# A change to a kernel

A Trainium2 kernel in raw Bass. Each change is traced through the code before it is run; then its result is given, and at the end why.

## The inputs

The reference program's inputs, by name, type and shape:

~~~text
L0_attn_x: float32 [4, 1024, 128]
L0_attn_conv_w: float32 [3, 128]
L0_attn_W_bc: float32 [128, 32]
L0_attn_b_bc: float32 [32]
L0_attn_W_dt: float32 [128, 8]
L0_attn_b_dt: float32 [8]
L0_attn_W_dtp: float32 [8, 128]
L0_attn_b_dtp: float32 [128]
L0_attn_A_log: float32 [128, 16]
L0_attn_Dcoeff: float32 [128]
L0_ffn_w_gate: float32 [352, 128]
L0_ffn_w_up: float32 [352, 128]
L0_ffn_w_down: float32 [128, 352]
~~~

## The kernel

This version passes the check below. Parts that the changes do not touch are left out, as marked.

~~~python
import concourse.bass as bass
from concourse import mybir
from contextlib import ExitStack
fp32 = mybir.dt.float32
bf16 = mybir.dt.bfloat16
u16 = mybir.dt.uint16
ALU = mybir.AluOpType
ACT = mybir.ActivationFunctionType
AX = mybir.AxisListType
BATCH, LENGTH, D = 4, 1024, 128
N = 16
RANK = 8
INNER = 352
UNIT = 512
UNITS = BATCH * LENGTH // UNIT
TILES = UNIT // 128
STATES = 4
E = 128 // STATES
QUADS = D // E
SETS = N // STATES
GROUPS = SETS * QUADS
# ... lines 22 to 24 left out
PAIRS = GROUPS // 2
SET_PAIRS = QUADS // 2
# ... lines 27 to 33 left out
PRODUCTS = 2 * SET_PAIRS
# ... lines 35 to 37 left out
SQUARE_SCALE = 2.0 ** 11 / 2.14
MAGIC_LOW, MAGIC_HIGH = 1.03125 * 2.0 ** 22, 7.0 * 2.0 ** 22
TIE_DOWN = 1.0 - 2.0 ** -23
CODE_SCALE = TIE_DOWN * TIE_DOWN
# ... lines 42 to 51 stand in the diff
    "dve h quant": {0: (1, False), 1: (4, False), 2: (5, True), 5: (8, False)}, "pool x norm": 3, "pool xq": 8,
# ... lines 53 to 60 stand in the diff
    return NEAR if f.first == UNITS - 2 else AT
def prep_places(u):
# ... lines 63 to 69 stand in the diff
    return t.rearrange("p (b a) -> p b a", a=1).broadcast_to([t.shape[0], t.shape[1], BLOCK])
class Unit:
    def __init__(self, first):
        self.first = first
    def at(self, each, more=0):
        return self.first * each + more
    def nth(self, each, more=0):
        return self.first // 2 * each + more
    def beyond(self, n):
        return self.first >= n
# ... lines 80 to 89 left out
        self.engine, self.semaphore, self.per_unit = engine, semaphore, per_unit
# ... lines 91 to 97 left out
def over(t, n):
    return t.rearrange("p (a t) -> p a t", a=1).broadcast_to([t.shape[0], n, t.shape[1]])
def build(nc, x, conv_w, w_bc, b_bc, w_dt, b_dt, w_dtp, b_dtp, a_log, dcoeff, w_gate, w_up, w_down, out):
# ... lines 101 to 104 left out
    with ctx:
        ctx.enter_context(nc.allow_non_contiguous_dma(reason="small weights by column; one row of x per unit"))
        def sb(name, shape, dt=fp32):
            return ctx.enter_context(nc.sbuf_tensor(name, shape, dt))
        def pb(name, shape):
            return ctx.enter_context(nc.psum_tensor(name, shape, fp32))
        def sem(name):
            return ctx.enter_context(nc.semaphore(name))
        ident = sb("ident", [128, 128])
        gather = sb("gather", [128, E])
        wbc = sb("wbc", [128, 2 * N])
        wbc_rep = sb("wbc_rep", [128, 2, SETS, 128])
        bbc_rep = sb("bbc_rep", [128, 2, SETS])
        bdt = sb("bdt", [RANK, 1])
        bdtp = sb("bdtp", [D, 1])
        wz = sb("wz", [D, D])
# ... lines 121 to 126 stand in the diff
        taps = sb("taps", [128, 3])
        dskip = sb("dskip", [128, 1])
        dskip1 = sb("dskip1", [128, 1])
        tap_diag = sb("tap_diag", [128, 3, 128])
        skip_diag = sb("skip_diag", [128, 128])
# ... lines 132 to 137 stand in the diff
        down_t = sb("down_t", [128, 3, D])
        x_tok = [sb(f"x_tok{h}", [128, TILES, D]) for h in range(2)]
        x_feat = [sb(f"x_feat{h}", [128, UNIT + 2]) for h in range(2)]
        u_feat = [sb(f"u_feat{h}", [128, UNIT]) for h in range(2)]
        tanh_c = sb("tanh_c", [128, UNIT])
        half_taps = sb("half_taps", [128, 3])
        dtx = sb("dtx", [128, 2, UNIT])
        dt_rep = [sb(f"dt_rep{h}", [128, QUADS, 2, UNIT]) for h in range(2)]
        c_rep = [sb(f"c_rep{h}", [128, SETS, UNIT]) for h in range(2)]
        db = [sb(f"db{j}", [128, QUADS, UNIT]) for j in range(DB)]
        states = [sb("states0", [128, GROUPS, UNIT]), sb("states1", [128, ODD_STATES, UNIT])]
        product = sb("product", [128, PRODUCTS, 2, UNIT])
        conv_0 = product[:, 0, 0, :]
        wdt_t, wdtp = (states[1][0:RANK, 3, i * D:(i + 1) * D] for i in range(2))
        r_feat = sb("r_feat", [128, UNIT])
        norm_bufs = [(sb(f"var{n}", [128, TILES]), sb(f"var_eps{n}", [128, TILES]), sb(f"rstd{n}", [128, TILES]))
                     for n in range(2)]
        x1 = [sb(f"x1_{h}", [128, TILES, D]) for h in range(X1)]
        xq = sb("xq", [128, TILES, D])
        xq_t = sb("xq_t", [128, UNIT])
        hidden = sb("hidden", [128, TILES, INNER])
        hq = sb("hq", [128, TILES, INNER])
        hq_t = sb("hq_t", [128, 3, UNIT])
# ... lines 161 to 178 left out
        wraw, wquant = flat(hidden[:])[:, 0:WCOLS], flat(hq[:])[:, 0:WCOLS]
# ... lines 180 to 198 left out
        ps_prep = pb("ps_prep", [128, UNIT])
# ... lines 200 to 216 left out
        last_states = [states[1][:], dt_rep[0][:].rearrange("p c i t -> p (c i) t"), c_rep[0][:]]
        def groups(s, k, n):
            if s.first < UNITS - 1:
                t = states[s.first % 2]
                k %= t.shape[1]
                return t[:, k:k + n, :]
            for t in last_states:
                if k < t.shape[1]:
                    return t[:, k:k + n, :]
                k -= t.shape[1]
# ... lines 227 to 232 left out
        vec_in = sem("vec_in")
# ... lines 234 to 254 left out
        prep_mm = sem("prep_mm")
        prep_evac = sem("prep_evac")
        tanh_done = sem("tanh_done")
        u_done = sem("u_done")
        dt_out = sem("dt_out")
        dt_done = sem("dt_done")
# ... lines 261 to 266 stand in the diff
        product_done = sem("product_done")
        sum_done = sem("sum_done")
        res_done = sem("res_done")
        gate_order = sem("gate_order")
# ... lines 271 to 310 left out
        last_product = sem("last_product")
# ... lines 312 to 323 left out
        def _(sp):
            def load(a, o):
                unit = a.at(1)
                if a.beyond(2):
                    sp.wait_ge(prep_mm, a.at(PREP_MM, 1 - 2 * PREP_MM))
                sp.dma_start(x_tok[o][:], x_tiles[bass.ds(unit, 1)].rearrange("a p q d -> (a p) q d"))\
                  .then_inc(x_in[o], 16)
            def load_halo(a, o):
                row = a.at(UNIT, -1 if o else UNIT)
                if a.beyond(2):
                    sp.wait_ge(sum_done, a.at(SETS, 1 - 2 * SETS))
                halo = x_feat[1][:, 0:1] if o else x_feat[0][:, UNIT + 1:UNIT + 2]
                sp.dma_start(halo, x_rows[:, bass.ds(row, 1)]).then_inc(halo_in[o], 16)
            load(Unit(0), 0)
            sp.dma_start(taps[:], conv_w.rearrange("k d -> d k")).then_inc(taps_in, 16)
# ... lines 339 to 341 left out
                (bdt[:], b_dt.rearrange("(p a) -> p a", a=1)),
                (bdtp[:], b_dtp.rearrange("(p a) -> p a", a=1)),
            ):
                sp.dma_start(dst, src).then_inc(z_in, 16)
# ... lines 346 to 351 stand in the diff
                sp.dma_start(wraw[:, i * 3 * D:(i * 3 + 2) * D].rearrange("p (j d) -> p j d", d=D),
                             w[0:2 * 128, :].rearrange("(j p) d -> p j d", p=128)).then_inc(w_in, 16)
                start, rows = CHUNKS[2]
                sp.dma_start(wraw[0:rows, (i * 3 + 2) * D:(i * 3 + 3) * D],
                             w[start:start + rows, :]).then_inc(w_in, 16)
            sp.dma_start(wraw[:, 6 * D:6 * D + INNER], w_down).then_inc(w_in, 16)
            load(Unit(1), 1)
            load_halo(Unit(1), 1)
            def replicate(a, o, quarters=range(QUADS)):
                sp.wait_ge(dt_out, a.at(1, 1))
                sp.wait_ge(dtx_done, a.at(1, 1))
# ... lines 363 to 368 stand in the diff
                sp.dma_start(out_tiles[bass.ds(unit, 1)].rearrange("a p q d -> (a p) q d"),
                             y_out[o][:].rearrange("p (q d) -> p q d", d=D)).then_inc(stored[o], 16)
            def step(b, a, s, f, g, h, p):
                if b is not None:
# ... lines 373 to 378 stand in the diff
                    store(h, 1 - p)
            replicate(Unit(0), 0, (0, 2, 3))
            def tail(f, g, h, p):
                store(h, p)
                for i in range(2):
                    if i:
                        store(g, 1 - p)
                    sp.wait_ge(last_y, i + 1)
                    sp.dma_start(out_tiles[bass.ds(f.at(1), 1)].rearrange("a p q d -> (a p) q d")[:, 2 * i:2 * i + 2],
# ... lines 388 to 390 left out
            for o in range(2):
                sp.wait_ge(stored[o], 16 * (UNITS // 2 + o))
        @block.scalar
        def _(act):
            channels = a_log.rearrange("(c a e) k -> c a e k", c=QUADS, a=1)
            for c in range(QUADS):
                act.dma_start(alog[:, c, :], channels[c].broadcast_to([STATES, E, N])).then_inc(alog_in, 16)
# ... lines 398 to 403 left out
            def decay(s, k, p):
                m, c = k // QUADS, k % QUADS
                if m == 0:
                    act.wait_ge(dt_in[c], s.at(16 * STATES, 16 * STATES))
# ... lines 408 to 412 left out
            def head(a):
                act.wait_ge(prep_mm, 1)
                nc.scalar.activation(x_feat[0][:, 1:UNIT + 1], ps_prep[:], ACT.Copy).then_inc(prep_evac, PREP_EVAC)
# ... lines 416 to 421 left out
                for n in range(STATES):
# ... lines 423 to 427 left out
                act.wait_ge(prep_mm, PREP_MM)
                nc.scalar.activation(dtx[:, 0, :], ps_prep[:], ACT.Softplus, bias=bz[:]).then_inc(dt_out, 1)
                act.wait_ge(dtx_done, 1)
                act.wait_ge(dt_out, 1)
                for n in range(STATES):
                    act.dma_start(dt_rep[0][n * E:(n + 1) * E, 1], dtx[E:2 * E]).then_inc(dt_in[1], 16)
# ... lines 434 to 436 left out
                act.wait_ge(scan_ready, 1 + STATES)
# ... lines 438 to 441 left out
            def c_of_first(m):
                act.wait_ge(head_c, m + 1)
                nc.scalar.activation(c_rep[0][:, m, :], ps_y[:], ACT.Identity,
                                     bias=bbc_rep[:, 1, m:m + 1]).then_inc(head_c_done, 1)
            def setup_weights(slot):
# ... lines 447 to 451 left out
                if slot == 10:
                    act.wait_ge(wt_ready, 3)
                    for j, (_, rows) in enumerate(CHUNKS):
                        nc.scalar.activation(down_t[0:rows, j, :], ps_f1[0:rows, j * D:(j + 1) * D], ACT.Copy,
                                             scale=CODE_SCALE / HIDDEN_SCALE).then_inc(wt_taken, 1)
            def x_of(a, o):
                act.wait_ge(prep_mm, a.at(PREP_MM, 1))
                if a.beyond(2):
                    act.wait_ge(sum_done, a.at(SETS, 1 - 2 * SETS))
                nc.scalar.activation(x_feat[o][:, 1:UNIT + 1], ps_prep[:], ACT.Copy).then_inc(prep_evac, 1)
            def u_of(a, o):
                act.wait_ge(prep_mm, a.at(PREP_MM, 2))
                if a.beyond(2):
                    act.wait_ge(b_mm, a.at(SETS, -SETS))
                nc.scalar.activation(u_feat[o][:], ps_prep[:], ACT.Silu).then_inc(u_done, 1)
            def dt_of(a):
                act.wait_ge(dtx_done, a.at(1))
                for c in range(QUADS):
                    act.wait_ge(dt_in[c], a.at(16 * STATES))
# ... lines 471 to 482 stand in the diff
                    act.wait_ge(h_norm_done, f.at(1))
                nc.scalar.activation(hidden[:, i, :], gate_bank(f, i)[:, 0:INNER], ACT.Silu).then_inc(silu_done, 1)
            def window(b, o, f):
                tables(SILU)
# ... lines 487 to 498 left out
            def variance(u, n, tile, out=None):
                if u.beyond(1):
# ... lines 501 to 505 left out
            def rstd_of(u, n):
                var, log_var, rstd = norm_bufs[n]
                act.wait_ge(var_done[n], u.at(1, 1))
                nc.scalar.activation(log_var[:], var[:], ACT.Ln, bias=eps[:, 0:1]).then_inc(ln_done[n], 1)
# ... lines 510 to 513 left out
            def gate(f, slot):
                if slot == AT["act r"]:
                    act.wait_ge(sum_done, f.at(SETS, SETS))
                    nc.scalar.activation(r_feat[:], ps_y[:], ACT.Copy).then_inc(res_done, 1)
                if slot == AT["act xq"]:
# ... lines 519 to 541 left out
            def down(h, o, slot, bank, rstd_here=False, out=None):
                for j in range(len(CHUNKS)):
                    if slot == AT["act hq"] + j:
# ... lines 545 to 547 left out
                if slot == AT["act variance"]:
                    act.wait_ge(down_mm, h.at(4, 4))
                    variance(h, 1, lambda i: bank[:, i * D:(i + 1) * D], out)
# ... lines 551 to 554 left out
            def normalised(h, o, tile, n=1, uses=0):
                act.wait_ge(rstd_done[n], h.at(1, 1 + uses))
                if h.beyond(2):
# ... lines 558 to 562 left out
            def step(b, a, s, f, g, h, p):
                first = not s.beyond(1)
                for k in range(GROUPS):
# ... lines 566 to 568 left out
                    if first:
# ... lines 570 to 573 left out
                        if k == FIRST["act window"]:
                            window(a, 1 - p, None)
# ... lines 576 to 578 left out
                    if f is not None and k == AT["act r variance"]:
                        act.wait_ge(gate_mm, f.at(2 + TILES, 1))
                        variance(f, 0, r_tile)
                        rstd_of(f, 0)
                    if f is not None and k == AT["act x square"]:
                        square_x(f, qx.norm)
                    if g is not None and k == AT["act h square"]:
# ... lines 586 to 595 stand in the diff
                        x_of(b, p)
                    if a is not None and k == AT["act window"]:
                        window(b, p, f)
            def tail(f, g, h, p):
# ... lines 600 to 623 left out
                def finish(n):
                    var, log_var, rstd = (t[:, 2 * n:2 * n + 2] for t in norm_bufs[0])
                    act.wait_ge(last_var, 2 * n + 2)
                    nc.scalar.activation(log_var, var, ACT.Ln, bias=eps[:, 0:1]).then_inc(last_ln, 1)
# ... lines 628 to 638 left out
                act.wait_ge(sum_done, f.at(SETS, SETS))
# ... lines 640 to 648 left out
                for i in range(TILES):
                    last = nc.scalar.activation(x1[f.first % X1][:, i, :], r_of_last(i), ACT.Copy,
# ... lines 651 to 661 left out
                down(g, 1 - p, AT["act hq"], ps_b)
                down(h, p, AT["act variance"], ps_prep, True, xq)
                down(g, 1 - p, AT["act hq"] + 1, ps_b)
                square(2)
                square(3)
                down(g, 1 - p, AT["act hq"] + 2, ps_b)
                evacuate(0)
                down(h, p, AT["act y"], ps_prep)
# ... lines 670 to 674 left out
                down(g, 1 - p, AT["act variance"], ps_b, True)
# ... lines 676 to 683 left out
        def _(pool):
# ... lines 685 to 689 left out
            nc.gpsimd.memset(eps[:], EPS).then_inc(masks, 1)
            pool.wait_ge(masks, 4)
            order_x, order_h = Order(pool, x_code_order, POOL_CODES), Order(pool, h_code_order, POOL_CODES)
            def times_c(s, j, p):
# ... lines 694 to 701 stand in the diff
                                        over(c_rep[p][:, j // SET_PAIRS, :], 2), ALU.mult).then_inc(product_done, 1)
            def norm_of(f):
                var, var_eps, rstd = norm_bufs[0]
                pool.wait_ge(var_done[0], f.at(1, 1))
                nc.gpsimd.tensor_tensor(var_eps[:], var[:], eps[:], ALU.add).then_inc(norm_order, 1)
                pool.wait_ge(norm_order, 1)
                nc.gpsimd.tensor_tensor(rstd[:], var_eps[:], power[:], ALU.pow).then_inc(rstd_done[0], 1)
            def code_sum(order, u, b, width, magic_done):
                order.unit(u)
                pool.wait_ge(magic_done, u.at(1, 1))
                order.mark(nc.gpsimd.tensor_tensor(b.norm[:, 0:width], b.norm[:, 0:width], b.magic[:, 0:width], ALU.add))
# ... lines 713 to 716 left out
            def gate(f, slot):
                if slot == AT["pool x norm"]:
                    pool.wait_ge(x_inv_done, f.at(1, 1))
                    nc.gpsimd.tensor_tensor(blocked(qx.norm[:]), blocked(flat(x1[f.first % X1][:])),
                                            spread_out(qx.inv[:, 0:TILES * D // BLOCK]), ALU.mult).then_inc(x_norm_done, 1)
                if slot == AT["pool xq"]:
# ... lines 723 to 725 left out
                    if f.beyond(1):
                        pool.wait_ge(gate_mm, f.at(2 + TILES, 2 - 2 - TILES))
                    nc.gpsimd.tensor_tensor(blocked(flat(xq[:])), blocked(qx.magic[:, 0:TILES * D]),
                                            spread_out(qx.scale[:, 0:TILES * D // BLOCK]), ALU.mult).then_inc(xq_done, 1)
            def quant(g, slot):
                if slot == AT["pool h norm"]:
                    pool.wait_ge(h_inv_done, g.at(1, 1))
                    nc.gpsimd.tensor_tensor(blocked(qh.norm[:]), blocked(flat(hidden[:])),
                                            spread_out(qh.inv[:]), ALU.mult).then_inc(h_norm_done, 1)
# ... lines 735 to 738 left out
                if slot == AT["pool hq"]:
                    order_h.need()
                    if g.beyond(1):
                        pool.wait_ge(down_mm, g.at(4, -1))
                    nc.gpsimd.tensor_tensor(blocked(flat(hq[:])), blocked(qh.magic[:]),
                                            spread_out(qh.scale[:]), ALU.mult).then_inc(hq_done, 1)
# ... lines 745 to 756 left out
            def tail(f, g, h, p):
                def normalise(i):
                    pool.wait_ge(last_inv, i)
                    nc.gpsimd.tensor_tensor(blocked(last_q[i].norm), blocked(hidden[:, i, :]),
                                            spread_out(last_q[i].inv), ALU.mult).then_inc(last_norm, 1)
                def code(i):
# ... lines 763 to 769 left out
                    nc.gpsimd.tensor_tensor(blocked(tail_hq[:, i]), blocked(q.magic), spread_out(q.scale),
                                            ALU.mult).then_inc(last_hq, 1)
# ... lines 772 to 782 left out
            def head():
                norm, magic = qh.norm[:, 0:WCOLS], qh.magic[:, 0:WCOLS]
                pool.wait_ge(w_magic_done, 1)
                nc.gpsimd.tensor_tensor(norm, norm, magic, ALU.add).then_inc(w_code_order, 1)
# ... lines 787 to 789 left out
                nc.gpsimd.tensor_tensor(blocked(wquant), blocked(norm), spread_out(qh.scale[:, 0:WCOLS // BLOCK]),
                                        ALU.mult).then_inc(wq_ready, 1)
# ... lines 792 to 794 left out
        def _(dve):
# ... lines 796 to 802 left out
            setup.mark(nc.vector.memset(x_feat[1][:, UNIT + 1:UNIT + 2], 0.0))
# ... lines 804 to 809 left out
            nc.vector.tensor_scalar(half_taps[:], taps[:], 0.5, None, ALU.mult).then_inc(conv_order, 1)
            nc.vector.tensor_scalar(center[:], ident[:], 1.0 / D, None, ALU.subtract)
            nc.vector.tensor_reduce(out=gather[:], in_=ident[:].rearrange("p (n e) -> p e n", n=STATES),
                                    axis=AX.X, op=ALU.add)
            dve.wait_ge(conv_order, 1)
            dve.wait_ge(prep_evac, PREP_EVAC)
            nc.vector.tensor_scalar(conv_0, x_feat[0][:, 1:UNIT + 1], half_taps[:, 1:2], None,
                                    ALU.mult).then_inc(conv_order, 1)
            dve.wait_ge(conv_order, 2)
            nc.vector.scalar_tensor_tensor(out=conv_0, in0=x_feat[0][:, 0:UNIT], scalar=half_taps[:, 0:1], in1=conv_0,
                                           op0=ALU.mult, op1=ALU.add).then_inc(conv_order, 1)
            dve.wait_ge(conv_order, 3)
            dve.wait_ge(halo_in[0], 16)
            nc.vector.scalar_tensor_tensor(out=conv_0, in0=x_feat[0][:, 2:UNIT + 2], scalar=half_taps[:, 2:3], in1=conv_0,
                                           op0=ALU.mult, op1=ALU.add).then_inc(conv_done, 1)
            dve.wait_ge(z_weights, 1)
            nc.vector.tensor_copy(wz[:], ps_f1[:, 0:D]).then_inc(z_ready, 1)
            nc.vector.tensor_tensor(bz[:], ps_f1[:, D:D + 1], bdtp[:], ALU.add).then_inc(z_ready, 1)
            dve.wait_ge(conv_done, 1)
# ... lines 829 to 835 stand in the diff
                                                 bbc[rows].rearrange("p (q n) -> p n q", n=STATES)[:, n]))
            for i in range(2):
                nc.vector.tensor_copy(
                    wbc_rep[:, i].rearrange("p m (n e) -> p (m n) e", n=STATES),
                    wbc[:, i * N:(i + 1) * N].rearrange("p (n a) -> p n a", a=1).broadcast_to([128, N, E]))
            setup.mark(nc.vector.tensor_scalar(dskip1[:], dskip[:], 1.0, None, ALU.add))
            setup.need()
            nc.vector.tensor_scalar(skip_diag[:], ident[:], dskip1[:], None, ALU.mult).then_inc(selectors, 1)
# ... lines 844 to 847 left out
            def quant_op(n, src, dst, b, width, twice=1.0):
# ... lines 849 to 860 left out
                if n == 1 and wide:
                    return nc.vector.tensor_scalar(b.scale[:].rearrange("p (a r) -> p a r", r=ROW), b.amax[:, :, 0:ROW],
                                                   1.0 / (6.0 * TIE_DOWN), 1e-12 * twice, ALU.mult, ALU.max)
                if n == 1 and b.square is not None:
                    return nc.vector.tensor_scalar(b.scale.rearrange("p (a r) -> p a r", a=TAIL_ROWS), b.amax,
                                                   1.0 / (6.0 * TIE_DOWN), 1e-12 * twice, ALU.mult, ALU.max)
                if n == 1:
                    return nc.vector.tensor_scalar(b.scale[:, 0:blocks], amax[:, 0:blocks], 1.0 / (6.0 * TIE_DOWN),
                                                   1e-12 * twice, ALU.mult, ALU.max)
                if n == 2:
                    return nc.vector.reciprocal(b.inv[:, 0:blocks], b.scale[:, 0:blocks])
                if n == 3:
                    return nc.vector.tensor_tensor(blocked(norm), blocked(src), spread_out(b.inv[:, 0:blocks]),
                                                   ALU.mult)
# ... lines 875 to 877 left out
                if n == 5:
                    return nc.vector.tensor_scalar(magic, magic, 1.0, MAGIC, ALU.max, ALU.mult)
# ... lines 880 to 889 left out
            def head():
                dve.wait_ge(dt_out, 1)
                nc.vector.tensor_tensor(dtx[:, 1, :], dtx[:, 0, :], x_feat[0][:, 1:UNIT + 1], ALU.mult).then_inc(dtx_done, 1)
# ... lines 893 to 903 left out
            def half_times_b(part):
                cs = slice(2 * part, 2 * part + 2)
                dve.wait_ge(b_mm, 1)
                for c in range(QUADS)[cs]:
                    dve.wait_ge(dt_in[c], 16 * STATES)
                nc.vector.scalar_tensor_tensor(
                    out=db[0][:, cs], in0=over(ps_b[:], 2), scalar=bbc_rep[:, 0, 0:1], in1=dt_rep[0][:, cs, 1, :],
                    op0=ALU.add, op1=ALU.mult).then_inc(db_done if part else db_half, 1)
            def times_b(s, m, p):
                dve.wait_ge(b_mm, s.at(SETS, m + 1))
                if m == 0:
                    for c in range(QUADS):
                        dve.wait_ge(dt_in[c], s.at(16 * STATES, 16 * STATES))
                if s.beyond(1) or m >= DB:
                    dve.wait_ge(scan_done, s.at(GROUPS, QUADS * (m - DB + 1)))
                nc.vector.scalar_tensor_tensor(
                    out=db[m % DB][:], in0=over(ps_b[:], QUADS), scalar=bbc_rep[:, 0, m:m + 1], in1=dt_rep[p][:, :, 1, :],
                    op0=ALU.add, op1=ALU.mult).then_inc(db_done, 1)
            def scan(s, k, p):
                ring = states[p].shape[1]
                if s.first == UNITS - 1 and k >= ring:
                    if k == ring + 2 * QUADS:
                        dve.wait_ge(product_done, s.at(PAIRS))
                elif p == 1 and k >= ring:
                    dve.wait_ge(product_done, s.at(PAIRS, (k - ring) // 2 + 1))
                elif s.beyond(2):
                    dve.wait_ge(product_done, s.at(PAIRS, (k - ring - GROUPS) // 2 + 1))
# ... lines 931 to 933 left out
                else:
                    dve.wait_ge(db_done, s.at(SETS, k // QUADS + 1))
                nc.vector.tensor_tensor_scan(
# ... lines 937 to 939 left out
                    op0=ALU.mult, op1=ALU.add).then_inc(scan_done, 1)
            def dtx_of(a, o):
                dve.wait_ge(dt_done, a.at(1))
                for c in range(QUADS):
                    dve.wait_ge(dt_in[c], a.at(16 * STATES))
                nc.vector.tensor_tensor(dtx[:, 1, :], ps_prep[:], x_feat[o][:, 1:UNIT + 1],
                                        ALU.mult).then_inc(dtx_done, 1)
            def gate(f, slot, early):
                src = flat(x1[f.first % X1][:])
                for n in [n for n, place in AT["dve x quant"].items() if place == (slot, early)]:
                    if n == 0:
                        order_g.unit(f)
                        dve.wait_ge(x1_done, f.at(1, 1))
                        if f.beyond(1):
                            dve.wait_ge(xq_done, f.at(1))
                    elif n == 5:
                        dve.wait_ge(x_square_done, f.at(1, 1))
                        if f.beyond(1):
# ... lines 958 to 963 left out
                    elif n == 5:
# ... lines 965 to 968 left out
                for i in [i for i, place in enumerate(places(f)["dve tiles"]) if place == slot and not early]:
                    dve.wait_ge(silu_done, f.at(TILES, i + 1))
                    dve.wait_ge(up_mm, f.at(TILES, i + 1))
                    nc.vector.tensor_tensor(hidden[:, i, :], hidden[:, i, :], up_bank(f, i)[:, 0:INNER],
                                            ALU.mult).then_inc(hidden_done, 1)
            def quant(g, slot, early):
                for n in [n for n, place in AT["dve h quant"].items() if place == (slot, early)]:
# ... lines 976 to 978 left out
                    elif n == 5:
# ... lines 980 to 982 left out
                    if n == 1 and g.beyond(1):
# ... lines 984 to 987 left out
                    elif n == 5:
                        last.then_inc(h_magic_done, 1)
                        assert order_q.n == DVE_QUANT, order_q.n
                    else:
                        order_q.mark(last)
# ... lines 993 to 1004 stand in the diff
                    if k == 2 and first:
                        half_times_b(1)
                    if k == 4 and first:
                        times_b(s, 1, p)
                    for m, slot in enumerate(AT["dve db"]):
# ... lines 1010 to 1023 left out
                    if a is not None and k == prep_places(a)["dve dtx"]:
                        dtx_of(a, 1 - p)
            def tail(f, g, h, p):
# ... lines 1027 to 1042 left out
                def norm_of_x():
# ... lines 1044 to 1052 left out
                    nc.vector.tensor_tensor(blocked(last_x_norm[:]), blocked(last_r_twin[:]), spread_out(x_inv),
                                            ALU.mult).then_inc(x_norm_done, 1)
# ... lines 1055 to 1059 left out
                def codes_of_x():
# ... lines 1061 to 1077 left out
                    nc.vector.tensor_tensor(blocked(flat(xq[:])), blocked(last_x_norm[:]), spread_out(x_scale),
                                            ALU.mult).then_inc(xq_done, 1)
                def held(i):
                    return last_q[i].norm if i in in_bank else hidden[:, i, :]
                def hidden_of_last(i):
                    dve.wait_ge(last_silu, i + 1)
                    dve.wait_ge(last_up_mm, i + 1)
                    nc.vector.tensor_tensor(held(i), hidden[:, i, :], last_up[i][:, 0:INNER],
                                            ALU.mult).then_inc(last_hidden, 1)
# ... lines 1087 to 1136 left out
        def _(pe):
            pe.wait_ge(masks, 2)
            def head(a):
# ... lines 1140 to 1142 left out
                last.then_inc(prep_mm, 1)
# ... lines 1144 to 1146 left out
                pe.wait_ge(prep_evac, PREP_EVAC)
                pe.wait_ge(z_ready, 2)
                pe.wait_ge(u_done, 1)
                nc.tensor.matmul(ps_prep[:], wz[:], u_feat[0][:], start=True, stop=True).then_inc(prep_mm, PREP_MM - 1)
# ... lines 1151 to 1154 left out
            def c_of_first(m):
                if m:
                    pe.wait_ge(head_c_done, m)
                nc.tensor.matmul(ps_y[:], wbc_rep[:, 1, m], u_feat[0][:], start=True, stop=True).then_inc(head_c, 1)
            def setup_weights(slot):
# ... lines 1160 to 1168 left out
                if slot == 9:
                    pe.wait_ge(wt_taken, 1)
                    for j, (start, rows) in enumerate(CHUNKS):
# ... lines 1172 to 1175 left out
            def sum_states(s, m, p):
                if m == 0 and s.beyond(1):
                    pe.wait_ge(res_done, s.at(1))
                elif m == 0:
                    pe.wait_ge(head_c_done, SETS)
                pe.wait_ge(product_done, s.at(PAIRS, (m + 1) * SET_PAIRS))
                if m == 0:
                    for c in range(QUADS):
                        nc.tensor.matmul(ps_y[c * E:(c + 1) * E, :], skip_diag[:, c * E:(c + 1) * E],
                                         x_feat[p][:, 1:UNIT + 1], start=True, stop=False)
                for c in range(QUADS):
                    last = nc.tensor.matmul(ps_y[c * E:(c + 1) * E, :], gather[:],
                                            product[:, (m * SET_PAIRS + c // 2) % PRODUCTS, c % 2, :],
                                            start=False, stop=(m == SETS - 1))
                last.then_inc(sum_done, 1)
            def prep(a, o, slot):
                at = prep_places(a)
                if slot == at["pe x"]:
                    pe.wait_ge(x_in[o], a.nth(16, 16))
                    pe.wait_ge(prep_evac, a.at(PREP_EVAC))
                    if not a.beyond(2):
                        pe.wait_ge(dt_out, 1)
                    for i in range(TILES):
                        last = nc.tensor.transpose(ps_prep[:, i * 128:(i + 1) * 128], x_tok[o][:, i, :], ident[:])
                    last.then_inc(prep_mm, 1)
                if slot in at["pe conv"]:
                    i = at["pe conv"].index(slot)
                    if i == 0:
                        pe.wait_ge(tap_diag_done, 1)
                        pe.wait_ge(prep_evac, a.at(PREP_EVAC, 1))
                        pe.wait_ge(halo_in[o], a.nth(16, 16))
                    for tap in ((0, 1, 2)[i:] if len(at["pe conv"]) == i + 1 else (i,)):
                        last = nc.tensor.matmul(ps_prep[:], tap_diag[:, tap], x_feat[o][:, tap:tap + UNIT],
                                                start=(tap == 0), stop=(tap == 2))
                    if tap == 2:
                        last.then_inc(prep_mm, 1)
# ... lines 1212 to 1223 stand in the diff
                nc.tensor.matmul(ps_b[:], wbc_rep[:, 0, m], u_feat[o][:], start=True, stop=True).then_inc(b_mm, 1)
            def gate(f, slot):
                if slot == AT["pe r"]:
                    pe.wait_ge(res_done, f.at(1, 1))
                    if f.beyond(1):
# ... lines 1229 to 1235 left out
                if f.first == UNITS - 2 and places(f)["pe xq"] - 4 <= slot < places(f)["pe xq"]:
                    pe.wait_ge(x1_done, f.at(1, 1))
                    unread(ps_f1, 2)
                if slot == places(f)["pe xq"]:
                    pe.wait_ge(x1_done, f.at(1, 1))
                    pe.wait_ge(xq_done, f.at(1, 1))
                    for i in range(TILES):
                        last = nc.tensor.transpose(ps_f1[:, i * 128:(i + 1) * 128], xq[:, i, :], ident[:])
# ... lines 1244 to 1248 left out
                else:
                    for i in [i for i, place in enumerate(AT["pe gate"]) if place == slot]:
                        gate_of(f, i)
                    for i in [i for i, place in enumerate(AT["pe up"]) if place == slot]:
                        up_of(f, i)
            def gate_of(f, i):
                if i == 0:
                    pe.wait_ge(xq_evac, f.at(1, 1))
                elif i > 1:
                    pe.wait_ge(silu_done, f.at(TILES, i - 1))
                elif f.beyond(2):
                    pe.wait_ge(y_done, f.at(1, -1))
                elif f.beyond(1):
# ... lines 1262 to 1293 left out
            def down(h, slot, bank, bank_free=None, turned=0):
                for j, (start, rows) in enumerate(CHUNKS):
                    if slot == AT["pe hq"] + j:
                        if j == 0:
                            pe.wait_ge(hq_done, h.at(1, 1))
                        elif j > turned:
# ... lines 1300 to 1302 left out
                        for i in range(TILES):
                            last = nc.tensor.transpose(bank[0:rows, i * 128:(i + 1) * 128],
                                                       hq[:, i, start:start + rows], ident[:])
                        last.then_inc(down_mm, 1)
                if slot in AT["pe down"]:
# ... lines 1308 to 1311 left out
                    for i in range(n * each, (n + 1) * each):
                        last = project(bank, slice(i * D, (i + 1) * D), x1[h.first % X1][:, i, :],
# ... lines 1314 to 1316 left out
            def step(b, a, s, f, g, h, p):
                first = not s.beyond(1)
                for k in range(GROUPS):
# ... lines 1320 to 1325 left out
                    for m, slot in enumerate(AT["pe B"]):
# ... lines 1327 to 1330 left out
                    for m, slot in enumerate(AT["pe sum"]):
                        if slot == k:
                            sum_states(s, m, p)
                        if slot == GROUPS + k and f is not None and (m == SETS - 1 or f.first < UNITS - 1):
                            sum_states(f, m, 1 - p)
                    if first:
                        setup_weights(k)
                        prep(a, 1 - p, k)
                    if f is not None:
# ... lines 1340 to 1349 stand in the diff
                        near_gate_of(f, 2)
                        near_gate_of(f, 3)
                        sum_states(s, SETS - 2, p)
            def tail(f, g, h, p):
                def sum_of_last():
                    m = SETS - 1
                    for c in range(QUADS):
                        pe.wait_ge(last_product, c + 1)
                        last = nc.tensor.matmul(ps_y[c * E:(c + 1) * E, :], gather[:],
                                                product[:, (m * SET_PAIRS + c // 2) % PRODUCTS, c % 2, :],
                                                start=False, stop=True)
                    last.then_inc(sum_done, 1)
                def r_of_last():
                    pe.wait_ge(res_done, f.at(1, 1))
                    pe.wait_ge(hidden_done, g.at(TILES, 2))
                    for bank in (last_r_twin, last_r):
                        if bank is last_r:
                            down(h, AT["pe hq"], ps_prep, (last_product, QUADS))
# ... lines 1368 to 1371 left out
                def x_of_last():
                    pe.wait_ge(x1_done, f.at(1, 1))
                    pe.wait_ge(xq_done, f.at(1, 1))
                    for i in range(TILES):
                        last = nc.tensor.transpose(last_r[:, i * 128:(i + 1) * 128], xq[:, i, :], ident[:])
# ... lines 1377 to 1462 left out
~~~

## The check

Each version is built for the chip and then run in the instruction-level simulator with its race detector on. The run must end, and the outputs must be finite and agree with the reference within bounds. A version can fail by a data race, a semaphore race, a deadlock, NaN or inf, wrong values, a read of memory that it has not written, or a refusal by the build. The simulator fills memory that was never written with NaN and refuses most reads of bytes that still belong to an earlier tile. The race detector takes semaphore waits and drains, with what follows from them, as order. Queue order serves between TensorE's matmuls and transposes, except in the row-tile case below; on another engine it does not order a compute instruction's write after an earlier compute instruction's read, whatever the distance. It also counts as data races, when nothing orders them, two engines on one PSUM bank and 32-partition quadrant, reads included; two matmuls from different row tiles of one tiling mode into one bank and quadrant; and two Pool instructions in which different Q7 cores both read or both write the same 16 partitions, the cores being counted from each operand's start partition. A wait on an engine's compute instruction covers its earlier compute instructions. Most reads of SBUF or PSUM bytes last written under another tensor's name are refused, padding included.

## Change 1, to the kernel above

~~~diff
--- before.py
+++ after.py
@@ -42,10 +42,10 @@
 HIDDEN_SCALE = 1.0
 EXP_LN, SILU, SOFTPLUS = 6, 18, 24
 AT = {
-    "pe x": 11, "pe conv": (13,), "pe z": 15, "pe B": (13, 1, 5, 10), "pe C": (5, 6, 8, 10),
+    "pe x": 11, "pe conv": (13,), "pe z": 15, "pe B": (13, 1, 5, 10), "pe C": 4,
     "pe sum": (8, 11, GROUPS, GROUPS), "pe r": 2, "pe xq": 12, "pe gate": (13, 13, 14, 14),
     "pe up": (15, 15, GROUPS, GROUPS), "pe hq": 4, "pe down": (7, 8), "act x": 12, "act window": 15,
-    "act C": (4, 7, 9, 10), "act r": 0, "act r variance": 3, "act x1": 3, "act xq": 12, "act hq": 3,
+    "act C": 5, "act r": 0, "act r variance": 3, "act x1": 3, "act xq": 12, "act hq": 3,
     "act variance": 10, "act y": 11, "act x square": 7, "act h square": 7, "dve db": (15, 3, 7, 11), "dve dtx": 1,
     "dve tiles": (GROUPS, GROUPS, GROUPS + 1, GROUPS + 1),
     "dve x quant": {0: (4, False), 1: (5, True), 2: (5, False), 5: (9, False)},
@@ -53,8 +53,8 @@
     "pool h norm": 4, "pool h sum": 13, "pool h codes": 15, "pool hq": GROUPS,
 }
 FIRST = {**AT,
-    "pe x": 0, "pe conv": (1, 2), "pe z": 3, "pe C": (7, 9, 10, 11), "act x": 0, "act window": 4,
-    "act C": (7, 8, 9, 11), "dve dtx": 6,
+    "pe x": 0, "pe conv": (1, 2), "pe z": 3, "pe C": 7, "act x": 0, "act window": 4,
+    "act C": 7, "dve dtx": 6,
 }
 NEAR = {**AT, "pe xq": 12, "pe tiles": 13, "act tables": 14, "act tiles": 14, "dve tiles": (16, 17, 18, 19)}
 def places(f):
@@ -63,7 +63,7 @@
     return FIRST if u.first == 1 else AT
 DVE_GATE, DVE_QUANT = 2, 2
 POOL_CODES = 2
-PREP_MM, PREP_EVAC = 3 + SETS, 1 + SETS
+PREP_MM, PREP_EVAC = 4, 2
 def blocked(t):
     return t.rearrange("p (b k) -> p b k", k=BLOCK)
 def spread_out(t):
@@ -121,6 +121,8 @@
         bz = sb("bz", [D, 1])
         alog = sb("alog", [128, QUADS, N])
         bbc = sb("bbc", [128, 2 * N])
+        bias_c = sb("bias_c", [N, 1])
+        c_rows = sb("c_rows", [N, UNIT])
         table_in = sb("table_in", [128, 2])
         aexp = sb("aexp", [128, QUADS, N])
         aneg = sb("aneg", [128, QUADS, SETS])
@@ -132,6 +134,7 @@
         power = sb("power", [128, TILES])
         eps = sb("eps", [128, TILES])
         center = sb("center", [128, 128])
+        c_spill = [nc.dram_tensor(f"c_spill{h}", [N, UNIT], fp32, kind="Internal").ap() for h in range(2)]
         WCOLS = 2 * 3 * D + INNER
         gate_t = sb("gate_t", [128, INNER])
         up_t = sb("up_t", [128, INNER])
@@ -261,6 +264,8 @@
         dtx_done = sem("dtx_done")
         dt_in = [sem(f"dt_in{c}") for c in range(QUADS)]
         b_mm = sem("b_mm")
+        c_in = [sem(f"c_in{m}") for m in range(SETS)]
+        c_out = sem("c_out")
         decay_done = sem("decay_done")
         db_done = sem("db_done")
         scan_done = sem("scan_done")
@@ -346,6 +351,7 @@
             for dst, src in (
                 (wbc[:], w_bc), (dskip[:], dcoeff.rearrange("(p a) -> p a", a=1)),
                 (bbc[:], b_bc.rearrange("(a k) -> a k", a=1).broadcast_to([128, 2 * N])),
+                (bias_c[:], b_bc[N:2 * N].rearrange("(p a) -> p a", a=1)),
             ):
                 sp.dma_start(dst, src).then_inc(vec_in, 16)
             for i, w in enumerate((w_gate, w_up)):
@@ -363,6 +369,17 @@
                 for c in quarters:
                     for n in range(STATES):
                         sp.dma_start(dt_rep[o][n * E:(n + 1) * E, c], dtx[c * E:(c + 1) * E]).then_inc(dt_in[c], 16)
+            def replicate_c(a, o):
+                sp.wait_ge(prep_evac, a.at(PREP_EVAC, 2))
+                if a.beyond(2):
+                    sp.wait_ge(product_done, a.at(PAIRS, -PAIRS))
+                sp.dma_start(c_spill[o][:], c_rows[:]).then_inc(c_out, 16)
+                sp.wait_ge(c_out, a.at(16))
+                for m in range(SETS):
+                    for n in range(STATES):
+                        row = m * STATES + n
+                        sp.dma_start(c_rep[o][n * E:(n + 1) * E, m, :],
+                                     c_spill[o][row:row + 1, :].broadcast_to([E, UNIT])).then_inc(c_in[m], 16)
             def store(h, o):
                 unit = h.at(1)
                 sp.wait_ge(y_done, h.at(1, 1))
@@ -373,6 +390,7 @@
                     load(b, p)
                 if a is not None:
                     replicate(a, 1 - p)
+                    replicate_c(a, 1 - p)
                 if b is not None:
                     load_halo(b, p)
                 if h is not None:
@@ -471,12 +489,11 @@
                 act.wait_ge(prep_mm, a.at(PREP_MM, 3))
                 nc.scalar.activation(dtx[:, 0, :], ps_prep[:], ACT.Softplus, bias=bz[:]).then_inc(dt_out, 1)
                 nc.scalar.activation(ps_prep[:], ps_prep[:], ACT.Softplus, bias=bz[:]).then_inc(dt_done, 1)
-            def c_of(a, o, m):
-                act.wait_ge(prep_mm, a.at(PREP_MM, 4 + m))
-                if m == 0 and a.beyond(2):
-                    act.wait_ge(product_done, a.at(PAIRS, -PAIRS))
-                nc.scalar.activation(c_rep[o][:, m, :], ps_prep[:], ACT.Identity,
-                                     bias=bbc_rep[:, 1, m:m + 1]).then_inc(prep_evac, 1)
+            def c_of(a):
+                act.wait_ge(prep_mm, a.at(PREP_MM, 4))
+                if a.beyond(2):
+                    act.wait_ge(c_out, a.at(16, -16))
+                nc.scalar.activation(c_rows[:], ps_prep[0:N, :], ACT.Identity, bias=bias_c[:]).then_inc(prep_evac, 1)
             def silu_of(f, i):
                 act.wait_ge(gate_mm, f.at(2 + TILES, 3 + i))
                 if i == 0 and f.beyond(1):
@@ -586,10 +603,8 @@
                         square_h(g)
                     if h is not None:
                         down(h, 1 - p, k, ps_f2, True)
-                    if a is not None:
-                        for m, slot in enumerate(prep_places(a)["act C"]):
-                            if k == slot:
-                                c_of(a, 1 - p, m)
+                    if a is not None and k == prep_places(a)["act C"]:
+                        c_of(a)
                     if f is not None and k == AT["act x1"]:
                         x1_of(f)
                     if b is not None and k == AT["act x"]:
@@ -694,8 +709,8 @@
                 pool.wait_ge(scan_done, s.at(GROUPS, 2 * j + 2))
                 if j % SET_PAIRS == 0 and not s.beyond(1):
                     pool.wait_ge(head_c_done, j // SET_PAIRS + 1)
-                elif j == 0:
-                    pool.wait_ge(prep_evac, s.at(PREP_EVAC, PREP_EVAC))
+                elif j % SET_PAIRS == 0:
+                    pool.wait_ge(c_in[j // SET_PAIRS], s.at(16 * STATES))
                 if j % SET_PAIRS == 0 and (s.beyond(1) or j >= PRODUCTS):
                     pool.wait_ge(sum_done, s.at(SETS, (j - PRODUCTS) // SET_PAIRS + 1))
                 nc.gpsimd.tensor_tensor(product[:, j % PRODUCTS], groups(s, 2 * j, 2),
@@ -829,7 +844,7 @@
             dve.wait_ge(tanh_done, 1)
             nc.vector.scalar_tensor_tensor(out=u_feat[0][:], in0=tanh_c[:], scalar=1.0, in1=conv_0,
                                            op0=ALU.add, op1=ALU.mult).then_inc(u_done, 1)
-            dve.wait_ge(vec_in, 16 * 3)
+            dve.wait_ge(vec_in, 16 * 4)
             for n in range(STATES):
                 rows = slice(n * E, (n + 1) * E)
                 setup.mark(nc.vector.tensor_copy(bbc_rep[rows].rearrange("p k m -> p (k m)"),
@@ -993,12 +1008,10 @@
             def times_last_c(s, k):
                 j = k // 2
                 dve.wait_ge(scan_done, s.at(GROUPS, k + 1))
-                dve.wait_ge(prep_evac, s.at(PREP_EVAC, PREP_EVAC))
+                dve.wait_ge(c_in[SETS - 1], s.at(16 * STATES))
                 dve.wait_ge(sum_done, s.at(SETS, (j - PRODUCTS) // SET_PAIRS + 1))
-                nc.vector.scalar_tensor_tensor(
-                    out=product[:, j % PRODUCTS, k % 2, :], in0=ps_prep[:], scalar=bbc_rep[:, 1, SETS - 1:SETS],
-                    in1=groups(s, k, 1)[:, 0, :],
-                    op0=ALU.add, op1=ALU.mult).then_inc(last_product, 1)
+                nc.vector.tensor_tensor(product[:, j % PRODUCTS, k % 2, :], c_rep[1][:, SETS - 1, :],
+                                        groups(s, k, 1)[:, 0, :], ALU.mult).then_inc(last_product, 1)
             def step(b, a, s, f, g, h, p):
                 first = not s.beyond(1)
                 for k in range(GROUPS):
@@ -1212,12 +1225,9 @@
                 if slot == at["pe z"]:
                     pe.wait_ge(u_done, a.at(1, 1))
                     nc.tensor.matmul(ps_prep[:], wz[:], u_feat[o][:], start=True, stop=True).then_inc(prep_mm, 1)
-            def c_of(a, o, m):
-                if m == 0:
-                    pe.wait_ge(dtx_done, a.at(1, 1))
-                else:
-                    pe.wait_ge(prep_evac, a.at(PREP_EVAC, 1 + m))
-                nc.tensor.matmul(ps_prep[:], wbc_rep[:, 1, m], u_feat[o][:], start=True, stop=True).then_inc(prep_mm, 1)
+            def c_of(a, o):
+                pe.wait_ge(dtx_done, a.at(1, 1))
+                nc.tensor.matmul(ps_prep[0:N, :], wbc[:, N:2 * N], u_feat[o][:], start=True, stop=True).then_inc(prep_mm, 1)
             def spread_b(u, m, o):
                 if u.beyond(1) or m:
                     pe.wait_ge(db_done, u.at(SETS, m))
@@ -1340,10 +1350,8 @@
                         gate(f, k)
                     if h is not None:
                         down(h, k, ps_f2, (hidden_done, g.at(TILES, TILES)) if k == AT["pe hq"] else None)
-                    if a is not None:
-                        for m, slot in enumerate(prep_places(a)["pe C"]):
-                            if slot == k:
-                                c_of(a, 1 - p, m)
+                    if a is not None and k == prep_places(a)["pe C"]:
+                        c_of(a, 1 - p)
                     if b is not None:
                         prep(b, p, k)
                     if a is None and k == GROUPS - 1:
~~~

### Trace

1. The diff, in order.
- AT and FIRST: "pe C" and "act C" become single slots, 4 and 5 (7 and 7 for unit 1).
- `PREP_MM, PREP_EVAC` become 4, 2 (were 7, 5, with SETS = 4).
- New SBUF: `bias_c` [16,1], `c_rows` [16,512]. New DRAM: `c_spill[0..1]`.
- New semaphores: `c_in[0..3]`, `c_out`.
- SP: a fourth `vec_in` load, `replicate_c`, and its call in `step`.
- ACT `c_of`: one evacuation of `ps_prep[0:N]` into `c_rows`.
- Pool `times_c`: waits on `c_in` per set. DVE: `vec_in` 64.
- DVE `times_last_c`: reads `c_rep[1]` instead of `ps_prep`.
- PE `c_of`: one matmul with `wbc[:, N:2*N]`.

2. Prep counts. Per unit PE increments `prep_mm` for x, conv, z and C, so 4. ACT increments `prep_evac` in `x_of` and `c_of`, so 2. Head: transpose +1 and the z matmul +`PREP_MM - 1` = 3, total 4; ACT's copy adds `PREP_EVAC` = 2. Unit 1: `c_of` waits `prep_mm` 4+4 = 8, SP waits `prep_evac` 2+2 = 4. Unit 7: 32 and 16. PE's "pe x" for unit 2 waits `prep_evac` 4, after unit 1's C evacuation. The counts agree.

3. Who writes the new operands? `bias_c` comes by the fourth load; DVE waits `vec_in` 64 before building `bbc_rep` and the selectors. The `wbc_rep` operand that PE uses in setup derives from `wbc` behind that same wait, and ACT's first C evacuations read `bbc_rep` after `head_c`. Thus PE's read of `wbc` and ACT's of `bias_c` are ordered through DVE. The matmul has K = 128, M = 16, N = 512: one fp32 bank. ACT reads only rows 0-15 of it, so stale rows 16-127 are not touched.

4. Does `c_rows` get overwritten while it is being spilled? ACT waits `c_out, a.at(16, -16)`: unit 2 waits 16, unit 7 waits 96. That is the full landing of the previous unit's spill. The next spill needs the very `prep_evac` that this instruction makes, so `c_out` cannot advance early. Closed by `act.wait_ge(c_out, a.at(16, -16))`.

5. DRAM and `c_rep` reuse. SP waits `c_out, a.at(16)` before the broadcasts read `c_spill[o]`; the Trainium skill's DMA page asks exactly for such a completion wait between dependent DMAs. For unit 2, `product_done` must reach PAIRS*1 = 8: unit 0's products are done, so its reads of `c_rep[0]` are over. For unit 4 it is 24: units 0-2 are done, and unit 2's products followed Pool's `c_in` waits, so unit 2's broadcasts out of `c_spill[0]` have landed. Both buffers are safe.

6. Deadlock? In step s, with a = s+1, SP's wait is on products of unit s-1. ACT's C evacuation needs PE's slot 4, which needs `dtx_done` from DVE's slot 1. None needs a product of unit s or the SP work behind it. In step 0 the order is PE C at 7, DVE dtx at 6, ACT C at 7. `load_halo(b)` follows and waits on set 0's sum of unit s, whose `c_in[0]` loads were issued one step before. No cycle appears.

7. Last unit. `times_last_c` multiplies `c_rep[1][:, 3, :]` by a state; Pool holds the other sets. `c_rep[0]` becomes state storage only behind `dve.wait_ge(product_done, s.at(PAIRS))` at `k == ring + 2 * QUADS`, so unit 6's products are over. `c_rep[1]` is not in `last_states`. Both inputs are SBUF fp32 of 128 partitions. Clean.

8. The new `c_in` counts. Each unit u from 1 to 7 issues four DMAs of 16 per set, so 64 per semaphore, and Pool waits `c_in[m] >= 64*u`: 64, 128, ..., 384 for unit 6. Units of both parities share `c_in[m]`. Can unit u+1's increments arrive before Pool's wait for unit u is over?
- `replicate_c(2)` waits `prep_evac` 2*2+2 = 6, then `product_done` 8 (unit 0 only), then `c_out` 32.
- Pool's wait on `c_in[3]` for unit 1 is at j = 6, ahead of its seventh product, the 15th overall. Nothing in 8 covers it.
- `prep_evac` 6 comes from ACT's slot 5 of step 1, fed by PE's slot 4 and DVE's slot 1. Pool's j = 6 needs `scan_done` 16+14 = 30, far later in the step.

9. Is unit 1's landing proved to SP some other way? `c_out` proves only the spills. `load_halo(Unit(2), 0)` was passed in step 0 and waits `sum_done` 4*2+1-8 = 1, a sum of unit 0. The SP queue itself does not help: the Trainium skill's DMA page says completion is not FIFO per issuing engine, and warns that two in-flight DMAs sharing a semaphore can let a wait pass before the first has landed. So with three of unit 1's four set-3 DMAs landed (48) and one of unit 2's (16), the wait for 64 is met while a 32-partition band of `c_rep[1][:, 3]` is still old.

10. Compare `dt_in`, also shared by parities. There `dt_of(a)` on ACT has `act.wait_ge(dt_in[c], a.at(16 * STATES))` before the `dt_out` that SP's `replicate` requires, so unit a-1's landing is ordered before unit a's issue. `x_in[o]`, `halo_in[o]` and `stored[o]` are split by parity. `c_in` has neither: its only printed waits are Pool's and the last unit's on DVE.

11. Does a middle trip close it? For a = 4, `product_done` 24 covers units 0-2, while unit 3's waits of 192 are open. For a = 7, `product_done` 48 covers units 0-5, while unit 6's waits of 384 are open. The gap is in every step. Some Pool and ACT lines are left out; no printed wait ties slot 5 to the current unit's set 3.

12. Weighing. Counts, operands, buffers and queue order hold. What remains is `c_in[m]`: increments from consecutive units are unordered with each other and with Pool's wait. On usual timing unit 1's loads land well before, so values would likely be right, but the missing order exists on every schedule. The forecast is a semaphore race, first at unit 2's broadcasts against Pool's wait for unit 1.

Verdict before the run: it fails with a semaphore race (chance of passing: 10 in 100).

### Result

The version passed the check.

## Why change 1 passed

A near version failed with a data race:

~~~text
RaceCondition: Single-core race (core 0)
READ(c_rows) without proper synchronization with prior op WRITE(c_rows) which is Activation instruction #39, but this READ is only synchronized with Activation instructions through #33. The current op is SDMA packets on HWDGE queue of SP (qSPDynamicHW) engines 0,1,2,3,4,5,6,7,8,9,10,11,12,13,14,15 (#47 on engine 0).
Prior Instruction I-475 : ACT Activation wait:S[prep_mm]>=8 out=[dt.float32@c_rows_set:[[512, 16], [1, 512]]] in=[dt.float32@ps_prep_set:[[512, 16], [1, 512]], dt.float32@bias_c_set:[[1, 16], [1, 1]], 1, 0] func=ActivationFunctionType.Identity  update:S[prep_evac]++1
[cut]
~~~

From that version to this one:

~~~diff
--- before.py
+++ after.py
@@ -371,5 +371,5 @@
                         sp.dma_start(dt_rep[o][n * E:(n + 1) * E, c], dtx[c * E:(c + 1) * E]).then_inc(dt_in[c], 16)
             def replicate_c(a, o):
-                sp.wait_ge(prep_evac, a.at(PREP_EVAC, 1))
+                sp.wait_ge(prep_evac, a.at(PREP_EVAC, 2))
                 if a.beyond(2):
                     sp.wait_ge(product_done, a.at(PAIRS, -PAIRS))
~~~

The easiest place to break is the hand-over of `c_rows` from ACT to the spill. `prep_evac` counts two evacuations per unit, `x_of` then `c_of`. With `PREP_EVAC` = 2 the head leaves 2, unit 1's `x_of` makes 3 and its `c_of` makes 4. `sp.wait_ge(prep_evac, a.at(PREP_EVAC, 2))` waits for 4, so the spill reads written rows.

The near version waited for 3, which `x_of` alone meets. The message names that pair: the write is I-475, Activation #39, behind `prep_mm` >= 8 (unit 1's C matmul), while the DMA read is synchronized only through #33.

`c_in[m]`, shared by consecutive units, is likely kept in order by `sp.wait_ge(c_out, a.at(16))`. The Trainium skill's DMA page says that a semaphore increment lands only after every earlier write from that SDMA engine, across queues. The message shows the spill on engines 0 to 15. `c_out` at 32 therefore proves that unit 1's broadcasts and their increments, issued earlier, have landed before unit 2's are issued. A version without that wait was not run.

The deciding rule for `c_rows` is the code's count, confirmed by the message; for `c_in` it is the skill page's.

On a chip. No chip run of this version is shown, and a pass in the simulator leaves that open.

The trace in hindsight. Step 9 went wrong with "`c_out` proves only the spills". It took "completion is not FIFO per issuing engine" as covering every pair of DMAs, but the DMA page gives that for a later k = 1 DMA after a k = 16 one. The spill's slowest dim is 16 rows on both sides, so by the page's rule it runs on 16 engines, and each engine's increment follows that engine's earlier writes. `sp.wait_ge(c_out, a.at(16))` stands between unit 1's broadcasts and unit 2's, so the mix of 48 and 16 in step 9 cannot arise.

Step 10's "`c_in` has neither" overlooks the same line, and step 12's "the missing order exists on every schedule" falls with it. Step 11's gap, reasoned from `product_done` alone, closes the same way for later units.

The second fault named, a stale band of `c_rep[1]`, is the same claim and is absent from the passing version. Step 2 did reach the count that the near version breaks, but did not say that one less would be met by `x_of`.

To carry over. When two rounds of DMAs share a semaphore, check whether the issuer waits in between for the full count of a later DMA on the same queue, with that DMA and the first round's all running on all 16 SDMA engines. Where one semaphore counts two evacuations per unit, check which of them meets the wait.
